# A change to a kernel

A Trainium2 kernel in raw Bass. Each change is traced through the code before it is run; then its result is given, and at the end why.

## The reference

~~~python
import numpy as np
import jax
import jax.numpy as jnp
def _softmax(x, axis=-1):
    return jax.nn.softmax(x, axis=axis)
def _gelu(x):
    return jax.nn.gelu(x, approximate=True)
def _silu(x):
    return jax.nn.silu(x)
def _sigmoid(x):
    return jax.nn.sigmoid(x)
def _layernorm(x, axis=-1, eps=1e-05):
    m = jnp.mean(x, axis=axis, keepdims=True)
    v = jnp.var(x, axis=axis, keepdims=True)
    return (x - m) / jnp.sqrt(v + eps)
def _scatter_add(tgt, idx, src, axis=0):
    return tgt.at[idx].add(src)
def _segment_sum(src, seg, n):
    return jax.ops.segment_sum(src, seg, n)
kernel_name = 'mk_seq_preln_d1_jaxref_r4_f49497'
def setup_inputs(seed: int=0):
    np.random.seed(seed)
    _w = jnp.asarray
    def _L0_attn_setup():
        import jax, jax.numpy as jnp
        import numpy as np
        D_MODEL = 512
        GN_EPS = 1e-05
        key = jax.random.key(seed)
        ks = jax.random.split(key, 6)
        B, T, D = (4, 512, D_MODEL)
        s = 1.0 / np.sqrt(D)
        return {'x': jax.random.normal(ks[0], (B, T, D), dtype=jnp.float32), 'Wr': jax.random.normal(ks[1], (D, D), dtype=jnp.float32) * s, 'Wk': jax.random.normal(ks[2], (D, D), dtype=jnp.float32) * s, 'Wv': jax.random.normal(ks[3], (D, D), dtype=jnp.float32) * s, 'Wo': jax.random.normal(ks[4], (D, D), dtype=jnp.float32) * s, 'decay': jnp.ones((D,), dtype=jnp.float32) * 0.99, 'gn_weight': jnp.ones((D,), dtype=jnp.float32), 'gn_bias': jnp.zeros((D,), dtype=jnp.float32)}
    _L0_attn_in = _L0_attn_setup()
    def _L0_ffn_setup():
        import jax, jax.numpy as jnp
        import numpy as np
        E = 64
        K = 4
        H = 512
        I = 384
        C = 64
        B, S = (1, 512)
        key = jax.random.key(seed)
        ks = jax.random.split(key, 8)
        sh = 1.0 / np.sqrt(H).astype(np.float32)
        si = 1.0 / np.sqrt(I).astype(np.float32)
        return {'x': jax.random.normal(ks[0], (B, S, H), jnp.float32), 'w_router': jax.random.normal(ks[1], (E, H), jnp.float32) * sh, 'w_gate': jax.random.normal(ks[2], (E, H, I), jnp.float32) * sh, 'w_up': jax.random.normal(ks[3], (E, H, I), jnp.float32) * sh, 'w_down': jax.random.normal(ks[4], (E, I, H), jnp.float32) * si, 'w_sh_gate': jax.random.normal(ks[5], (H, I), jnp.float32) * sh, 'w_sh_up': jax.random.normal(ks[6], (H, I), jnp.float32) * sh, 'w_sh_down': jax.random.normal(ks[7], (I, H), jnp.float32) * si}
    _L0_ffn_in = _L0_ffn_setup()
    _d = {'L0_attn_x': _L0_attn_in['x'], 'L0_attn_Wr': _L0_attn_in['Wr'], 'L0_attn_Wk': _L0_attn_in['Wk'], 'L0_attn_Wv': _L0_attn_in['Wv'], 'L0_attn_Wo': _L0_attn_in['Wo'], 'L0_attn_decay': _L0_attn_in['decay'], 'L0_attn_gn_weight': _L0_attn_in['gn_weight'], 'L0_attn_gn_bias': _L0_attn_in['gn_bias'], 'L0_ffn_w_router': _L0_ffn_in['w_router'], 'L0_ffn_w_gate': _L0_ffn_in['w_gate'], 'L0_ffn_w_up': _L0_ffn_in['w_up'], 'L0_ffn_w_down': _L0_ffn_in['w_down'], 'L0_ffn_w_sh_gate': _L0_ffn_in['w_sh_gate'], 'L0_ffn_w_sh_up': _L0_ffn_in['w_sh_up'], 'L0_ffn_w_sh_down': _L0_ffn_in['w_sh_down']}
    _x0 = _d['L0_attn_x']
    _d['L0_attn_x'] = jax.random.normal(jax.random.fold_in(jax.random.key(seed), 1), (2, 1024, 512), dtype=_x0.dtype)
    del _x0
    return _d
def reference(L0_attn_x, L0_attn_Wr, L0_attn_Wk, L0_attn_Wv, L0_attn_Wo, L0_attn_decay, L0_attn_gn_weight, L0_attn_gn_bias, L0_ffn_w_router, L0_ffn_w_gate, L0_ffn_w_up, L0_ffn_w_down, L0_ffn_w_sh_gate, L0_ffn_w_sh_up, L0_ffn_w_sh_down):
    def _L0_attn_ref(x, Wr, Wk, Wv, Wo, decay, gn_weight, gn_bias):
        import jax, jax.numpy as jnp
        import numpy as np
        D_MODEL = 512
        GN_EPS = 1e-05
        B, T, D = x.shape
        r = jax.nn.sigmoid(jnp.einsum('btd,ed->bte', x, Wr))
        k = jnp.einsum('btd,ed->bte', x, Wk)
        v = jnp.einsum('btd,ed->bte', x, Wv)
        d = jax.nn.sigmoid(decay)
        log_decay = jnp.log(jnp.clip(d, 1e-07, None))
        pos = jnp.arange(T, dtype=x.dtype)
        scale = jnp.exp(pos[:, None] * log_decay[None, :])
        scaled = k * v / jnp.clip(scale, 1e-10, None)[None]
        state = jnp.cumsum(scaled, axis=1) * scale[None]
        out = r * state
        mean = jnp.mean(out, axis=(1, 2), keepdims=True)
        var = jnp.mean(jnp.square(out - mean), axis=(1, 2), keepdims=True)
        normed = (out - mean) * jax.lax.rsqrt(var + GN_EPS)
        normed = normed * gn_weight + gn_bias
        return jnp.einsum('btd,ed->bte', normed, Wo)
    def _L0_ffn_ref(x, w_router, w_gate, w_up, w_down, w_sh_gate, w_sh_up, w_sh_down):
        import jax, jax.numpy as jnp
        import numpy as np
        E = 64
        K = 4
        H = 512
        I = 384
        C = 64
        B, S = (1, 512)
        b, s, h = x.shape
        xf = x.reshape(-1, h)
        T = xf.shape[0]
        P = T * K
        logits = xf @ w_router.T
        top_vals, top_idx = jax.lax.top_k(logits, K)
        w_tok = jax.nn.softmax(top_vals.astype(jnp.float32), axis=-1)
        e_flat = top_idx.reshape(-1)
        tok_flat = jnp.repeat(jnp.arange(T), K)
        w_flat = w_tok.reshape(-1)
        order = jnp.argsort(e_flat)
        tok_s = tok_flat[order]
        w_s = w_flat[order]
        counts = jnp.zeros((E,), jnp.int32).at[e_flat].add(1)
        offsets = jnp.cumsum(counts) - counts
        pos = offsets[:, None] + jnp.arange(C)[None, :]
        valid = jnp.arange(C)[None, :] < counts[:, None]
        pos_c = jnp.clip(pos, 0, P - 1)
        tok_ec = tok_s[pos_c]
        w_ec = jnp.where(valid, w_s[pos_c], 0.0)
        x_ec = xf[tok_ec]
        g = jax.nn.silu(jnp.einsum('ech,ehi->eci', x_ec, w_gate))
        u = jnp.einsum('ech,ehi->eci', x_ec, w_up)
        y = jnp.einsum('eci,eih->ech', g * u, w_down)
        contrib = (y * w_ec[..., None]).reshape(-1, h)
        combined = jnp.zeros_like(xf).at[tok_ec.reshape(-1)].add(contrib)
        sg = jax.nn.silu(xf @ w_sh_gate)
        su = xf @ w_sh_up
        combined = combined + sg * su @ w_sh_down
        return combined.reshape(b, s, h)
    x = L0_attn_x
    x = x + _L0_attn_ref(_layernorm(x, axis=-1), L0_attn_Wr, L0_attn_Wk, L0_attn_Wv, L0_attn_Wo, L0_attn_decay, L0_attn_gn_weight, L0_attn_gn_bias)
    x = x + _L0_ffn_ref(_layernorm(x, axis=-1), L0_ffn_w_router, L0_ffn_w_gate, L0_ffn_w_up, L0_ffn_w_down, L0_ffn_w_sh_gate, L0_ffn_w_sh_up, L0_ffn_w_sh_down)
    return x
_drawn_inputs = setup_inputs
def setup_inputs(seed=0):
    import zlib
    import numpy as np
    out = dict(_drawn_inputs(seed))
    spreads = {'L0_attn_decay': (0.9900000095367432, 0.2),
     'L0_attn_gn_weight': (1.0, 0.2),
     'L0_attn_gn_bias': (0.0, 0.1)}
    factors = {}
    for name, (base, spread) in spreads.items():
        noise = np.random.default_rng([zlib.crc32(name.encode()), seed]).standard_normal(out[name].shape)
        drawn = base * np.exp(spread * noise) if base else spread * noise
        out[name] = jnp.asarray(drawn.astype(out[name].dtype))
    for name, factor in factors.items():
        out[name] = (out[name] * factor).astype(out[name].dtype)
    return out
~~~

## The kernel

This version passes the check below. Parts that the changes do not touch are left out, as marked.

~~~python
from contextlib import ExitStack
import concourse.bass as bass
from concourse import mybir
F32 = mybir.dt.float32
F32R = mybir.dt.float32r
U32 = mybir.dt.uint32
I32 = mybir.dt.int32
ALU = mybir.AluOpType
ACT = mybir.ActivationFunctionType
AX = mybir.AxisListType
P = 128
SEQS, T, D = 2, 1024, 512
TOKENS = SEQS * T
KC = D // P
TILES = T // P
HALF = 512
STEPS = KC * T // HALF
# ... lines 18 to 20 left out
LN_EPS = 1e-5
SENTINEL, TAKEN = -3.0e38, -3.3e38
NORMS = 2 * TILES + 1
MEMBER = 4096.0
GROUPS = E // 4
W = KC * I
PIECES = 2
ADD = 16
ADDS = 5 * ADD
def moe_block(nc, x, wr, wk, wv, wo, decay, gn_w, gn_b, w_router, w_gate, w_up, w_down,
              sh_gate, sh_up, sh_down, out):
    xw_dram = nc.dram_tensor("xw_dram", [TOKENS, ROW], F32, kind="Internal").ap()
    xt_dram = nc.dram_tensor("xt_dram", [TOKENS // P, P, D], F32, kind="Internal").ap()
    with ExitStack() as ctx:
        def sem(name):
            return ctx.enter_context(nc.semaphore(name))
        def sem2(name):
# ... lines 38 to 44 stand in the diff
        def room(size):
            at = top[0]
            top[0] += size
            return at
        def tile(name, shape, dt=F32, at=None):
            size = 4
            for n in shape[1:]:
                size *= n
            return nc.alloc_sbuf_tensor_at(name, shape, dt, offset=room((size + 31) // 32 * 32) if at is None else at)
        K4 = 4 * T
        ident = tile("ident", [P, P])
# ... lines 56 to 62 stand in the diff
        wo_hi, wo_lo = tile("wo_hi", [P, KC, D], F32R), tile("wo_lo", [P, KC, D], F32R)
        row_w, row_b = tile("row_w", [P, D]), tile("row_b", [P, D])
        w_at = [room(2 * 3 * W * 4) for _ in range(2)]
        w_sb = [tile(f"w_sb{u}", [P, 2, 3, W], at=w_at[u]) for u in range(2)]
        w_hi, w_lo = ([tile(f"{n}_{part}", [P, KC, D], F32R, at=w_at[0] + (3 * side + i) * 2 * K4)
                       for i, n in enumerate(("wr", "wv", "wk"))] for side, part in enumerate(("hi", "lo")))
        x_lo = [tile(f"x_lo{k}", [P, T], F32R, at=w_at[0] + 12 * K4 + k * K4) for k in range(KC)]
        ring_at = w_at[0] + 16 * K4
        RING = 4
        ring = [tile(f"ring{i}", [P, D], at=ring_at + i * 2048) for i in range(RING)]
        assert ring_at + RING * 2048 <= top[0]
        xhi_at = room(4 * K4)
        x_hi = tile("x_hi", [P, KC, T], F32R, at=xhi_at)
        scale_at, inv_at, out_at = room(4 * K4), room(4 * K4), room(8 * K4)
        scale, inv = tile("scale", [P, KC, T], at=scale_at), tile("inv", [P, KC, T], at=inv_at)
# ... lines 78 to 80 left out
        r_sb = [tile(f"r_sb{u}", [P, HALF], at=rx_at + u * 2048) for u in range(2)]
        v_sb = [tile(f"v_sb{u}", [P, HALF], at=vx_at + u * 2048) for u in range(2)]
        state = [tile(f"state{u}", [P, HALF], at=st_at + u * 2048) for u in range(2)]
        carry = tile("carry", [P, KC])
        row = tile("row", [P, D], at=st_at)
        pos_i = tile("pos_i", [P, T], I32, at=st_at)
        xin_at, xn_at, xw_at = room(K4), room(K4), room(K4)
        xin = [tile(f"xin{u}", [P, D], at=xin_at + u * 2048) for u in range(2)]
        xn = [tile(f"xn{u}", [P, D], at=xn_at + u * 2048) for u in range(2)]
        kv = tile("kv", [P, HALF], at=xw_at)
        x2_second = tile("x2_second", [P, TILES, D], at=inv_at)
        x2 = [ring[n % RING] for n in range(TILES)] + [x2_second[:, n, :] for n in range(TILES)]
        xw_spots = [xw_at, xw_at + 2048, vx_at, vx_at + 2048]
        xw_ring = [tile(f"xw_ring{i}", [P, D], at=a) for i, a in enumerate(xw_spots)]
        xw = [xw_ring[n % 4] for n in range(TILES)] + [tile(f"xw{n}", [P, D], at=(xin_at if n < 2 else scale_at) + n * 2048) for n in range(TILES)]
# ... lines 96 to 104 stand in the diff
        grstd, grow = tile("grstd", [P, 1]), tile("grow", [P, 1])
        logits = tile("logits", [P, TILES, E + 4])
        top8 = tile("top8", [P, TILES, 8])
        pick8 = tile("pick8", [P, TILES, 8])
        mask = tile("mask", [P, TILES, E], at=xn_at)
        wgt = tile("wgt", [P, TILES, E], at=xn_at + 2048)
        wsum = tile("wsum", [P, TILES, 1])
        key = tile("key", [E, T], at=xin_at)
        cand = tile("cand", [E, SEQS * C])
        slots = tile("slots", [E, C], )
        bump = tile("bump", [E, C])
        tok2 = tile("tok2", [E, 2, C])
        idx = tile("idx", [P, E], U32)
        pair_idx = tile("pair_idx", [P, E // 2], U32)
        gidx = [tile(f"gidx{u}", [P, 1], U32) for u in range(2)]
# ... lines 120 to 135 left out
        def gate_up(u, e, which):
            return w_sb[u][:, e, which, :].rearrange("p (c n) -> p c n", c=KC)
        def down(u, e):
            return w_sb[u][:, e, 2, :].rearrange("p (c n) -> p c n", c=IC)
        sh_gu = [sh_sb[:, w, :].rearrange("p (c n) -> p c n", c=KC) for w in range(2)]
        sh_dn = sh_sb[:, 2, :].rearrange("p (c n) -> p c n", c=IC)
        def chunk(ap, c, n=KC):
            return ap.rearrange("p (m c) -> p c m", c=n)[:, c, :]
        def need(eng, s, v):
            if not isinstance(v, int) or v > 0:
                eng.wait_ge(s, v)
        dec_in, vectors_in = sem("dec_in"), sem("vectors_in")
        raw_in = [sem(f"raw_in{i}") for i in range(4)]
        router_in = sem("router_in")
        sh_full = sem("sh_full")
        ident_steps = sem("ident_steps")
        const_ready = sem("const_ready")
        setup = sem("setup")
        hi_ready, lo_ready = sem("hi_ready"), sem("lo_ready")
        wo_hi_ready, wo_lo_ready = sem("wo_hi_ready"), sem("wo_lo_ready")
        rows_ready, rows_copied = sem("rows_ready"), sem("rows_copied")
        xin_full, ring_full = sem2("xin_full"), [sem(f"ring_full{i}") for i in range(RING)]
        var_ready, rstd_ready = sem("var_ready"), sem("rstd_ready")
        xn_ready = sem("xn_ready")
        xn_turned = sem("xn_turned")
        xhi_ready, xlo_ready = sem("xhi_ready"), sem("xlo_ready")
        inv_ready = sem("inv_ready")
        r_ready, k_ready, v_ready = sem("r_ready"), sem("k_ready"), sem("v_ready")
        sig_done, vcopy_done = sem("sig_done"), sem("vcopy_done")
        rscaled, vscaled = sem("rscaled"), sem("vscaled")
        kv_done, out_done = sem("kv_done"), sem("out_done")
        dve_seq = sem("dve_seq")
        pool_seq = sem("pool_seq")
        gpart_ready = sem("gpart_ready")
        gmean_ready = sem("gmean_ready")
        stat_done = sem("stat_done")
        outhi_done, outlo_done = sem("outhi_done"), sem("outlo_done")
# ... lines 173 to 201 left out
        class Steps:
            def __init__(self, eng, s):
                self.eng, self.s, self.base, self.n = eng, s, 0, 0
            def then(self, ins, apart=False):
                self.n += 1
                ins.then_inc(self.s, 1)
                self.eng.wait_ge(self.s, self.base + self.n)
                if apart:
                    self.eng.nop(nofuse=True)
# ... lines 211 to 218 left out
        def _(sp):
# ... lines 220 to 244 left out
            sp.dma_start(dec[:, 0, :], decay.rearrange("(p c) -> p c", c=KC)).then_inc(dec_in, 16)
# ... lines 246 to 285 left out
                    load_matrix(j, 0, k)
                load_shared_tile(j)
                for k in range(3):
                    load_matrix(j, 1, k)
        @block.gpsimd
        def _(pool):
            seq = Steps(pool, pool_seq)
            pool.iota(pos_i[:, :], pattern=[[1, T]], base=0, channel_multiplier=0).then_inc(const_ready, 1)
            pool.memset(minus_half[:, :], -0.5)
            pool.memset(ident[:, :], 0.0).then_inc(ident_steps, 1)
            pool.wait_ge(ident_steps, 1)
            pool.affine_select(out=ident[:, :], in_=ident[:, :], compare_op=ALU.not_equal, fill=1.0,
                               base=0, pattern=[[-1, P]], channel_multiplier=1).then_inc(ident_steps, 1)
            norms = [0]
            def powers(count):
# ... lines 301 to 307 stand in the diff
            pool.memset(mean_mat[:, :], 1.0 / P)
            pool.memset(ones[:, :], 1.0).then_inc(const_ready, 1)
            for i in range(3):
                powers(1)
                pool.wait_ge(hi_ready, i + 1)
                pool.tensor_tensor(w_lo[i][:, :, :], raw[i][:, :, :], w_hi[i][:, :, :].bitcast(F32),
                                   ALU.subtract).then_inc(lo_ready, 1)
            powers(2)
            def scale_step(s):
                u, b, c = s % 2, s // STEPS, s % KC
                h = s % STEPS // KC
                t = slice(h * HALF, (h + 1) * HALF)
                pool.wait_ge(vcopy_done, s + 1)
                if b == 0:
                    pool.wait_ge(inv_ready, s + 1)
                pool.tensor_tensor(v_sb[u][:, :], v_sb[u][:, :], inv[:, c, t], ALU.mult).then_inc(vscaled, 1)
                pool.wait_ge(sig_done, s + 1)
                pool.tensor_tensor(r_sb[u][:, :], r_sb[u][:, :], scale[:, c, t], ALU.mult).then_inc(rscaled, 1)
            def out_low(s):
# ... lines 327 to 329 left out
                pool.tensor_tensor(out_lo[:, c, t], r_sb[u][:, :], out_hi[:, c, t].bitcast(F32),
                                   ALU.subtract).then_inc(outlo_done, 1)
            def add_row(n):
                b = n // TILES
                _, full, value = xc_place(n)
                pool.wait_ge(row_ready, b + 1)
                pool.wait_ge(full, value)
                pool.tensor_tensor(x2[n][:, :], x2[n][:, :], row[:, :], ALU.add).then_inc(xrow_done, 1)
            def store_weights(b):
                pool.wait_ge(wgt_ready, b + 1)
                pool.dma_start(xw_dram[b * T:(b + 1) * T, D:ROW].rearrange("(i p) e -> p i e", p=P),
                               wgt[:, :, :]).then_inc(wgt_stored, 16)
            for s in range(STEPS):
                scale_step(s)
                if s < 2:
                    powers(1)
                if s == 1:
                    pool.memset(logits[:, :, E:], SENTINEL)
                    pool.memset(pick8[:, :, TOPK:], SENTINEL)
                    pool.iota(ramp[:, :], pattern=[[-1, T]], base=TOKENS, channel_multiplier=0,
                              allow_small_or_imprecise_dtypes=True).then_inc(const_ready, 1)
                if s:
                    out_low(s - 1)
            powers(1)
# ... lines 354 to 364 stand in the diff
                    out_low(s - 1)
                if s == STEPS + 4:
                    store_weights(0)
# ... lines 368 to 377 stand in the diff
                need(pool, wcol_ready[u], j)
                seq.then(pool.tensor_copy(gidx[u][:, :], pair_idx[:, bass.ds(j * 2 + u, 1)]), apart=True)
                pool.indirect_dma_start(out=xg[u][:, :], out_offset=None, in_=xw_dram[:, :],
                                        in_offset=bass.IndirectOffsetOnAxis(ap=gidx[u][:, :], axis=0),
                                        ).then_inc(xg_full[u], 16)
            def add_group(j):
                n = 0
                for u in range(2):
                    for e, (y, ready) in enumerate(((yA, yA_ready), (yB, yB_ready))):
                        pool.wait_ge(ready[u], j + 1)
                        seq.then(pool.tensor_copy(sidx[e][:, :], idx[0:C, bass.ds(j * 4 + u * 2 + e, 1)]), apart=True)
                        need(pool, added, j * ADDS + n * ADD)
                        pool.nop(nofuse=True)
                        pool.indirect_dma_start(out=out[:, :],
                                                out_offset=bass.IndirectOffsetOnAxis(ap=sidx[e][:, :], axis=0),
                                                in_=y[u][:, :], in_offset=None,
                                                compute_op=ALU.add).then_inc(added, ADD)
# ... lines 395 to 397 left out
                pool.dma_start(out[bass.ds(j * P, P), :], yS[:, :], accum_op=ALU.add).then_inc(added, ADD)
# ... lines 399 to 408 left out
            before = seq.n
            with pool.Fori(1, GROUPS - 1) as j:
                seq.loop(j - 1, 6, before)
# ... lines 412 to 414 left out
            seq.base, seq.n = 0, before + 6 * (GROUPS - 2)
# ... lines 416 to 418 left out
        def _(act):
# ... lines 420 to 427 left out
            def step(s):
                u = s % 2
                act.wait_ge(r_ready, s + 1)
                need(act, outlo_done, s - 1)
# ... lines 432 to 436 left out
                act.activation(r_sb[u][:, :], ps_r[u][:, :], ACT.Sigmoid).then_inc(sig_done, 1)
# ... lines 438 to 443 left out
                act.activation(v_sb[u][:, :], ps_v[u][:, :], ACT.Copy).then_inc(vcopy_done, 1)
# ... lines 445 to 452 left out
            def turned_xw(n):
# ... lines 454 to 460 left out
                if n % TILES == 0:
                    act.wait_ge(outlo_done, (b + 1) * STEPS)
# ... lines 463 to 468 left out
                act.wait_ge(xwT_ready, n + 1)
                act.dma_start(xt_dram[n], xwT[n][:, :, :].rearrange("p c t -> p (c t)")).then_inc(xwT_stored[n % 4], 16)
            def exponentials(b):
                act.wait_ge(diff_ready, b + 1)
                act.activation(wgt[:, :, :], wgt[:, :, :], ACT.Exp).then_inc(exp_done, 1)
            act.wait_ge(dec_in, 16)
            act.activation(dec[:, 1, :], dec[:, 0, :], ACT.Sigmoid).then_inc(setup, 1)
            act.wait_ge(setup, 2)
            act.activation(dec[:, 3, :], dec[:, 2, :], ACT.Ln).then_inc(setup, 1)
            act.wait_ge(setup, 3)
            act.wait_ge(const_ready, 1)
            for c in range(KC):
                act.activation(scale[:, c, :], pos_i[:, :], ACT.Exp, scale=dec[:, 3, c:c + 1]).then_inc(setup, 1)
            for n in range(4):
                turned_x(n)
# ... lines 484 to 489 stand in the diff
            act.activation(row_b[:, :], ps_v[1][:, :], ACT.Copy).then_inc(rows_copied, 1)
            act.wait_ge(vectors_in, 16 * 2)
            act.wait_ge(raw_in[3], 16)
            for c in range(KC):
                act.activation(wo_hi[:, c, :], raw[3][:, c, :], ACT.Copy, scale=gnw_sb[:, c:c + 1]).then_inc(wo_hi_ready, 1)
            for s in range(STEPS):
                step(s)
                if s:
                    out_high(s - 1)
                if s < 4:
                    turned_x(4 + s)
            out_high(STEPS - 1)
            turned_x(TILES)
            for i in range(TILES):
                if i + 1 < TILES:
# ... lines 505 to 516 left out
            def group(j):
# ... lines 518 to 523 left out
                    need(act, u_ready[u], j)
                    act.activation(xT[u][:, :, :], ps_xt[:, :].rearrange("p (c t) -> p c t", c=KC),
                                   ACT.Copy).then_inc(xT_ready[u], 1)
                    silu(u, u)
                silu(2, 0)
                for u in range(2):
                    act.wait_ge(d_ready[u], j + 1)
                    act.wait_ge(wcol_ready[u], j + 1)
                    need(act, added, (j - 1) * ADDS + (2 * u + 1) * ADD)
                    act.activation(yA[u][:, :], ps_d[u][0:C, :], ACT.Copy, scale=wcol[u][0:C, :]).then_inc(yA_ready[u], 1)
                act.wait_ge(d_ready[2], j + 1)
                need(act, added, (j - 1) * ADDS + ADDS)
                act.activation(yS[:, :], ps_d[0][:, :], ACT.Copy).then_inc(yS_ready, 1)
            groups(act, group)
        @block.vector
        def _(dve):
# ... lines 540 to 558 stand in the diff
                x_tile, full, value = xin_place(n)
                dve.wait_ge(full, value)
                row_stats(x_tile)
            def x_norm(n):
                need(dve, xn_turned, n - 1)
                normalise(xin_place(n)[0], xn[n % 2]).then_inc(xn_ready, 1)
            def x_low(n):
                bank_n = n % 2 if n < TILES else 1
                i = n % TILES
                dve.wait_ge(xhi_ready, n + 1)
                if n == TILES:
                    dve.wait_ge(k_ready, STEPS)
                for k in range(KC):
                    t = slice(i * P, (i + 1) * P)
                    ins = dve.tensor_tensor(x_lo[k][:, t], ps_t[bank_n][:, k * P:(k + 1) * P],
                                            x_hi[:, k, t].bitcast(F32), ALU.subtract)
                ins.then_inc(xlo_ready, 1)
# ... lines 576 to 583 stand in the diff
                dve.wait_ge(vscaled, s + 1)
                dve.tensor_tensor(kv[:, :], ps_k[u][:, :], v_sb[u][:, :], ALU.mult).then_inc(kv_done, 1)
                dve.wait_ge(kv_done, s + 1)
                seq.then(dve.tensor_tensor_scan(state[u][:, :], ones[:, :].to_broadcast([P, HALF]), kv[:, :],
                                                0.0 if h == 0 else carry[:, c:c + 1], ALU.mult, ALU.add))
                if h == 0:
                    seq.then(dve.tensor_copy(carry[:, c:c + 1], state[u][:, HALF - 1:HALF]))
                dve.wait_ge(rscaled, s + 1)
                dve.tensor_tensor(r_sb[u][:, :], state[u][:, :], r_sb[u][:, :], ALU.mult).then_inc(out_done, 1)
                dve.wait_ge(out_done, s + 1)
                dve.bn_stats(gstats[:, s % STEPS, :], r_sb[u][:, :]).then_inc(stat_done, 1)
            def partition_mean(b):
                dve.wait_ge(stat_done, (b + 1) * STEPS)
                dve.nop(nofuse=True)
                dve.bn_aggr(gmv[:, :], gstats[:, :, :].rearrange("p a b -> p (a b)")).then_inc(gpart_ready, 1)
            def partition_variance(b):
                dve.wait_ge(gmean_ready, 2 * b + 1)
                dve.wait_ge(gpart_ready, 2 * b + 1)
                seq.then(dve.tensor_copy(gtmp[:, 0:1], ps_mean[:, 0:1]))
                seq.then(dve.tensor_tensor(gtmp[:, 1:2], gmv[:, 0:1], gtmp[:, 0:1], ALU.subtract))
                dve.scalar_tensor_tensor(out=gtmp[:, 2:3], in0=gtmp[:, 1:2], scalar=gtmp[:, 1:2], in1=gmv[:, 1:2],
                                         op0=ALU.mult, op1=ALU.add).then_inc(gpart_ready, 1)
            def sequence_variance(b):
                dve.wait_ge(gmean_ready, 2 * b + 2)
                give_variance(ps_mean[:, 1:2])
            def sequence_row(b):
                seq.then(dve.tensor_copy(grstd[:, :], take_power()[:, :]))
                seq.then(dve.tensor_tensor(grow[:, :], gtmp[:, 0:1], grstd[:, :], ALU.mult))
                if b == 0:
                    dve.wait_ge(rows_copied, 2)
                seq.then(dve.tensor_scalar(row[:, :], row_w[:, :], grow[:, :], None, ALU.mult))
                dve.tensor_tensor(row[:, :], row_b[:, :], row[:, :], ALU.subtract).then_inc(row_ready, 1)
            def residual(n):
                dve.wait_ge(y_ready, n + 1)
                dve.wait_ge(xrow_done, n + 1)
                dve.scalar_tensor_tensor(out=x2[n][:, :], in0=ps_y[n % 4][:, :], scalar=grstd[:, :], in1=x2[n][:, :],
                                         op0=ALU.mult, op1=ALU.add).then_inc(x2_done, 1)
                dve.wait_ge(x2_done, n + 1)
                row_stats(x2[n])
            def second_norm(n):
                if 4 <= n < TILES:
                    dve.wait_ge(xw_turned, n - 3)
                    dve.wait_ge(xw_stored[n % 4], 16)
                normalise(x2[n], xw[n]).then_inc(xw_ready, 1)
            def take_logits(n):
                dve.wait_ge(logit_ready, n + 1)
                dve.tensor_copy(logits[:, n % TILES, 0:E], ps_l[n % 2][:, 0:E]).then_inc(logit_copied, 1)
            def route(b):
                dve.wait_ge(const_ready, 3)
                dve.wait_ge(logit_copied, (b + 1) * TILES)
                for i in range(TILES):
                    dve.max(top8[:, i, :], logits[:, i, 0:E]).then_inc(dve_seq, 1)
                    seq.n += 1
                dve.wait_ge(dve_seq, seq.n)
                seq.then(dve.tensor_copy(pick8[:, :, 0:TOPK], top8[:, :, 0:TOPK]))
# ... lines 639 to 643 left out
                for i in range(TILES):
                    dve.match_replace(logits[:, i, :], pick8[:, i, :], logits[:, i, :], TAKEN).then_inc(dve_seq, 1)
                    seq.n += 1
                dve.wait_ge(dve_seq, seq.n)
                dve.tensor_scalar(mask[:, :, :], logits[:, :, 0:E], TAKEN, None, ALU.is_equal).then_inc(mask_ready, 1)
                seq.then(dve.memset(logits[:, :, E:], SENTINEL))
                yield
                for h in range(2):
                    dve.wait_ge(mask_turned, 2 * b + h + 1)
                    dve.scalar_tensor_tensor(out=key[:, h * HALF:(h + 1) * HALF], in0=ps_t[h][0:E, :], scalar=MEMBER,
                                             in1=ramp[:, h * HALF:(h + 1) * HALF],
                                             op0=ALU.mult, op1=ALU.add).then_inc(keys_made, 1)
                dve.wait_ge(exp_done, b + 1)
                dve.wait_ge(mask_ready, b + 1)
                seq.then(dve.tensor_tensor(wgt[:, :, :], wgt[:, :, :], mask[:, :, :], ALU.mult))
                seq.then(dve.tensor_reduce(wsum[:, :, 0], wgt[:, :, :], AX.X, ALU.add))
                seq.then(dve.reciprocal(wsum[:, :, :], wsum[:, :, :]))
                dve.tensor_tensor(wgt[:, :, :], wgt[:, :, :], wsum[:, :, :].to_broadcast([P, TILES, E]),
                                  ALU.mult).then_inc(wgt_ready, 1)
                yield
                dve.wait_ge(keys_made, 2 * b + 2)
                for k in range(C // 8):
                    best = cand[:, b * C + 8 * k:b * C + 8 * k + 8]
                    seq.then(dve.max(best, key[:, :]))
                    if k < C // 8 - 1:
                        seq.then(dve.match_replace(key[:, :], best, key[:, :], -1.0))
                    yield
            dve.wait_ge(ident_steps, 1)
            x_stats(0)
            for n in range(1, 6):
                x_stats(n)
                x_norm(n - 1)
# ... lines 676 to 684 stand in the diff
            for s in range(STEPS):
                if s + 1 < STEPS:
                    invert(s + 1)
                if s in (1, 2):
                    for c in (2 * s - 2, 2 * s - 1):
                        dve.wait_ge(wo_hi_ready, c + 1)
                        dve.scalar_tensor_tensor(out=wo_lo[:, c, :], in0=raw[3][:, c, :], scalar=gnw_sb[:, c:c + 1],
                                                 in1=wo_hi[:, c, :].bitcast(F32), op0=ALU.mult,
                                                 op1=ALU.subtract).then_inc(wo_lo_ready, 1)
                step(s)
                if s < 4:
                    x_low(4 + s)
                if s < 2:
                    x_stats(6 + s)
                    x_norm(6 + s)
            x_stats(TILES)
            partition_mean(0)
            x_norm(TILES)
            partition_variance(0)
# ... lines 704 to 717 stand in the diff
            routing = route(0)
            for s in range(STEPS, 2 * STEPS):
                step(s)
                for _ in range(1 if s < STEPS + 3 else 2):
                    next(routing, None)
            for _ in routing:
                pass
            partition_mean(1)
# ... lines 726 to 733 stand in the diff
            take_logits(2 * TILES - 1)
            for _ in route(1):
                pass
            seq.then(dve.tensor_scalar(cand[:, C:], cand[:, C:], -float(T), None, ALU.add))
            for k in range(C // 8):
                seq.then(dve.max(slots[:, 8 * k:8 * k + 8], cand[:, :]))
                if k < C // 8 - 1:
                    seq.then(dve.match_replace(cand[:, :], slots[:, 8 * k:8 * k + 8], cand[:, :], -1.0))
            seq.then(dve.tensor_scalar(bump[:, :], slots[:, :], MEMBER, MEMBER, ALU.is_ge, ALU.mult))
            seq.then(dve.tensor_tensor(slots[:, :], slots[:, :], bump[:, :], ALU.subtract))
            for h in range(2):
                dve.tensor_scalar(tok2[:, h, :], slots[:, :], -1.0, float(TOKENS), ALU.mult, ALU.add).then_inc(tok_ready, 1)
            dve.wait_ge(tok_turned, 1)
            dve.tensor_copy(idx[:, :], ps_g[0][:, 0:E]).then_inc(idx_ready, 1)
            dve.tensor_copy(pair_idx[0:C, :], chunk(ps_g[0][0:C, 0:E], 0, 2)).then_inc(idx_ready, 1)
            dve.tensor_copy(pair_idx[C:P, :], chunk(ps_g[0][C:P, 0:E], 1, 2)).then_inc(idx_ready, 1)
            def group(j):
                def gated(n, u):
# ... lines 752 to 754 left out
                    dve.tensor_tensor(gu[n][:, :], sg[n][:, :], ps_u[u][:, 0:I], ALU.mult).then_inc(gu_ready[n], 1)
# ... lines 756 to 759 left out
                def y_odd(u):
# ... lines 761 to 763 left out
                    dve.tensor_scalar(yB[u][:, :], ps_d[u][C:P, :], wcol[u][C:P, :], None, ALU.mult).then_inc(yB_ready[u], 1)
# ... lines 765 to 779 left out
        def _(pe):
# ... lines 781 to 787 left out
            def output_rows():
                pe.wait_ge(vectors_in, 16 * 2)
                pe.wait_ge(raw_in[3], 16)
                for ps, vector in ((ps_r[1], gnw_sb), (ps_v[1], gnb_sb)):
# ... lines 792 to 795 left out
            def step(s):
# ... lines 797 to 805 left out
                for i, (ps, free, ready) in enumerate(((ps_r, sig_done, r_ready), (ps_v, vcopy_done, v_ready),
                                                       (ps_k, kv_done, k_ready))):
                    if s == 0:
                        pe.wait_ge(lo_ready, i + 1)
                    need(pe, free, s - 1)
                    parts = []
                    for k in range(KC):
                        hi, lo = chunk(w_hi[i][:, k, :], c), chunk(w_lo[i][:, k, :], c)
                        parts += [(hi, x_hi[:, k, t]), (hi, x_lo[k][:, t]), (lo, x_hi[:, k, t])]
                    for n, (w, xp) in enumerate(parts):
                        ins = pe.matmul(ps[u][:, :], w, xp, start=(n == 0), stop=(n == len(parts) - 1))
                    ins.then_inc(ready, 1)
            def average(b, n):
                pe.wait_ge(gpart_ready, 2 * b + n + 1)
                pe.matmul(ps_mean[:, n:n + 1], mean_mat[:, :], gmv[:, 0:1] if n == 0 else gtmp[:, 2:3],
# ... lines 821 to 829 stand in the diff
                for c in range(KC):
                    hi, lo = out_hi[:, c, i * P:(i + 1) * P], out_lo[:, c, i * P:(i + 1) * P]
                    parts += [(hi, wo_hi[:, c, :]), (hi, wo_lo[:, c, :]), (lo, wo_hi[:, c, :])]
                for m, (o, w) in enumerate(parts):
                    ins = pe.matmul(ps_y[n % 4][:, :], o, w, start=(m == 0), stop=(m == len(parts) - 1))
                ins.then_inc(y_ready, 1)
            def turn_xw(n):
                b = n // TILES
                bank_n = n % 2 if b else 0
                pe.wait_ge(xw_ready, n + 1)
                if n == 0:
                    pe.wait_ge(xlo_ready, TILES - 1)
                elif b and n < TILES + 2:
                    pe.wait_ge(keys_made, 2)
                else:
                    pe.wait_ge(xwT_ready, n - 1 if b else n)
                for c in range(KC):
                    ins = pe.transpose(ps_t[bank_n][:, c * P:(c + 1) * P], chunk(xw[n][:, :], c), ident[:, :])
                ins.then_inc(xw_turned, 1)
            def router(n):
                pe.wait_ge(xwT_ready, n + 1)
                if n % TILES < 2:
                    pe.wait_ge(kv_done, (n // TILES + 1) * STEPS)
                else:
                    pe.wait_ge(logit_copied, n - 1)
                for c in range(KC):
                    ins = pe.matmul(ps_l[n % 2][:, 0:E], xwT[n][:, c, :], router_sb[:, c, :],
                                    start=(c == 0), stop=(c == KC - 1))
                ins.then_inc(logit_ready, 1)
# ... lines 859 to 862 left out
                for h in range(2):
                    for i in range(TILES // 2):
                        ins = pe.transpose(ps_t[h][0:E, i * P:(i + 1) * P], mask[:, h * (TILES // 2) + i, :], ident[:, :])
                    ins.then_inc(mask_turned, 1)
            pe.wait_ge(ident_steps, 2)
            for n in range(4):
                turn_x(n)
                if n == 2:
                    output_rows()
            for s in range(STEPS):
                step(s)
                if s < 4:
                    turn_x(4 + s)
            turn_x(TILES)
            pe.wait_ge(wo_lo_ready, KC)
# ... lines 878 to 885 stand in the diff
            first_projections(0)
            pe.wait_ge(router_in, 16)
# ... lines 888 to 907 stand in the diff
            pe.wait_ge(idx_ready, 3)
            pe.wait_ge(sh_full, 16 * 3)
            def group(j):
                def weights_in(j, u, k):
                    for n in range(2 * PIECES):
                        pe.wait_ge(w_full[n], j * 96 + 16 * (u * 3 + k + 1))
                def turn_tokens(u):
                    pe.wait_ge(xg_full[u], 16 * (j + 1))
                    if u == 0:
                        need(pe, guT_ready[2], j)
                    else:
                        pe.wait_ge(xT_ready[0], j + 1)
                    for c in range(KC):
                        ins = pe.transpose(ps_xt[:, c * P:(c + 1) * P], chunk(xg[u][:, 0:D], c), ident[:, :])
                    ins.then_inc(xg_turned[u], 1)
# ... lines 923 to 1007 left out
~~~

## The check

Each version is built for the chip and then run in the instruction-level simulator with its race detector on. The run must end, and the outputs must be finite and agree with the reference within bounds. A version can fail by a data race, a semaphore race, a deadlock, NaN or inf, wrong values, a read of memory that it has not written, or a refusal by the build. The simulator fills memory that was never written with NaN and refuses most reads of bytes that still belong to an earlier tile.

## Change 1, to the kernel above

~~~diff
--- before.py
+++ after.py
@@ -38,7 +38,7 @@
             return [sem(f"{name}{u}") for u in range(2)]
         bank = [ctx.enter_context(nc.psum_tensor(f"bank{i}", [P, 512], F32)) for i in range(8)]
         ps_r, ps_k, ps_v, ps_t = bank[0:2], bank[2:4], bank[4:6], bank[6:8]
-        ps_y, ps_l, ps_mean = ps_r + ps_v, ps_k, ps_k[1]
+        ps_y, ps_l, ps_mean = [ps_r[0], ps_v[0], ps_r[1], ps_v[1]], ps_k, ps_k[1]
         ps_g, ps_u, ps_xt, ps_ht, ps_d = bank[0:2], bank[2:4], bank[4], bank[5], bank[6:8]
         start = (nc.sbuf_base + 63) // 64 * 64
         top = [start]
@@ -56,7 +56,7 @@
         mean_mat = tile("mean_mat", [P, P])
         ones = tile("ones", [P, 1])
         minus_half = tile("minus_half", [P, 1])
-        dec = tile("dec", [P, 4, KC])
+        dec = tile("dec", [P, 5, KC])
         gnw_sb, gnb_sb = tile("gnw_sb", [P, KC]), tile("gnb_sb", [P, KC])
         ramp = tile("ramp", [E, T])
         router_sb = tile("router_sb", [P, KC, E])
@@ -96,9 +96,9 @@
         xwT_ring = [tile(f"xwT{i}", [P, KC, P], at=a) for i, a in enumerate((rx_at, rx_at + 2048, vx_at, vx_at + 2048))]
         xwT = [xwT_ring[n % 2] for n in range(TILES)] + [xwT_ring[n % 4] for n in range(TILES)]
         stats = tile("stats", [P, 6])
-        mv = [tile(f"mv{u}", [P, 2]) for u in range(2)]
-        var_eps = [tile(f"var_eps{u}", [P, 1]) for u in range(2)]
-        rstd = [tile(f"rstd{u}", [P, 1]) for u in range(2)]
+        mv = [tile(f"mv{u}", [P, 2]) for u in range(4)]
+        var_eps = [tile(f"var_eps{u}", [P, 1]) for u in range(4)]
+        rstd = [tile(f"rstd{u}", [P, 1]) for u in range(4)]
         gstats = tile("gstats", [P, STEPS, 6])
         gmv = tile("gmv", [P, 2])
         gtmp = tile("gtmp", [P, 4])
@@ -301,7 +301,7 @@
                 for _ in range(count):
                     n = norms[0]
                     pool.wait_ge(var_ready, n + 1)
-                    pool.tensor_tensor(rstd[n % 2][:, :], var_eps[n % 2][:, :], minus_half[:, :],
+                    pool.tensor_tensor(rstd[n % 4][:, :], var_eps[n % 4][:, :], minus_half[:, :],
                                        ALU.pow).then_inc(rstd_ready, 1)
                     norms[0] += 1
             powers(1)
@@ -354,11 +354,13 @@
             out_low(STEPS - 1)
             powers(1)
             add_row(0)
+            add_row(1)
             for i in range(TILES):
+                powers(1)
                 if i + 1 < TILES:
                     powers(1)
-                    add_row(i + 1)
-                powers(1)
+                if i + 2 < TILES:
+                    add_row(i + 2)
             for s in range(STEPS, 2 * STEPS):
                 scale_step(s)
                 if s > STEPS:
@@ -368,10 +370,11 @@
             out_low(2 * STEPS - 1)
             powers(1)
             add_row(TILES)
+            add_row(TILES + 1)
             for n in range(TILES, 2 * TILES):
-                if n + 1 < 2 * TILES:
-                    add_row(n + 1)
                 powers(1)
+                if n + 2 < 2 * TILES:
+                    add_row(n + 2)
             store_weights(1)
             def gather(j, u):
                 need(pool, xg_turned[u], j)
@@ -484,6 +487,9 @@
                 if n < 3:
                     act.wait_ge(raw_in[n], 16)
                     act.activation(w_hi[n][:, :, :], raw[n][:, :, :], ACT.Copy).then_inc(hi_ready, 1)
+            act.wait_ge(setup, 4 + KC)
+            for c in range(KC):
+                act.activation(inv[:, c, :], pos_i[:, :], ACT.Exp, scale=dec[:, 4, c:c + 1]).then_inc(setup, 1)
             act.wait_ge(rows_ready, 1)
             act.activation(row_w[:, :], ps_r[1][:, :], ACT.Copy).then_inc(rows_copied, 1)
             act.wait_ge(rows_ready, 2)
@@ -540,19 +546,19 @@
             seq = Steps(dve, dve_seq)
             norms = [0, 0]
             def give_variance(var):
-                dve.tensor_scalar(var_eps[norms[0] % 2][:, :], var, LN_EPS, None, ALU.add).then_inc(var_ready, 1)
+                dve.tensor_scalar(var_eps[norms[0] % 4][:, :], var, LN_EPS, None, ALU.add).then_inc(var_ready, 1)
                 norms[0] += 1
             def take_power():
                 norms[1] += 1
                 dve.wait_ge(rstd_ready, norms[1])
-                return rstd[(norms[1] - 1) % 2]
+                return rstd[(norms[1] - 1) % 4]
             def row_stats(src):
-                u = norms[0] % 2
+                u = norms[0] % 4
                 seq.then(dve.bn_stats(stats[:, :], src[:, :]))
                 seq.then(dve.bn_aggr(mv[u][:, :], stats[:, :]))
                 give_variance(mv[u][:, 1:2])
             def normalise(src, dst):
-                u = norms[1] % 2
+                u = norms[1] % 4
                 r = take_power()
                 return dve.tensor_scalar(dst[:, :], src[:, :], mv[u][:, 0:1], r[:, :], ALU.subtract, ALU.mult)
             def x_stats(n):
@@ -576,8 +582,7 @@
             def invert(s):
                 c, h = s % KC, s // KC
                 t = slice(h * HALF, (h + 1) * HALF)
-                seq.then(dve.tensor_scalar(inv[:, c, t], scale[:, c, t], 1e-10, None, ALU.max))
-                dve.reciprocal(inv[:, c, t], inv[:, c, t]).then_inc(inv_ready, 1)
+                dve.tensor_scalar(inv[:, c, t], inv[:, c, t], 1e10, None, ALU.min).then_inc(inv_ready, 1)
             def step(s):
                 u, c, h = s % 2, s % KC, s % STEPS // KC
                 dve.wait_ge(k_ready, s + 1)
@@ -676,9 +681,12 @@
                 if n == 1:
                     dve.wait_ge(setup, 1)
                     dve.tensor_scalar(dec[:, 2, :], dec[:, 1, :], 1e-7, None, ALU.max).then_inc(setup, 1)
+                if n == 2:
+                    dve.wait_ge(setup, 3)
+                    dve.tensor_scalar(dec[:, 4, :], dec[:, 3, :], -1.0, None, ALU.mult).then_inc(setup, 1)
                 if n >= 2:
                     x_low(n - 2)
-            dve.wait_ge(setup, 3 + KC)
+            dve.wait_ge(setup, 4 + 2 * KC)
             invert(0)
             x_norm(5)
             dve.wait_ge(const_ready, 2)
@@ -704,14 +712,16 @@
             x_low(TILES)
             sequence_variance(0)
             sequence_row(0)
+            residual(0)
+            x_stats(TILES + 1)
             for i in range(TILES):
+                second_norm(i)
                 if i + 1 < TILES:
-                    x_stats(TILES + 1 + i)
                     x_norm(TILES + 1 + i)
-                residual(i)
-                if i + 1 < TILES:
+                    residual(i + 1)
+                    if i + 2 < TILES:
+                        x_stats(TILES + 2 + i)
                     x_low(TILES + 1 + i)
-                second_norm(i)
                 if i >= 1:
                     take_logits(i - 1)
             take_logits(TILES - 1)
@@ -726,8 +736,10 @@
             partition_variance(1)
             sequence_variance(1)
             sequence_row(1)
+            residual(TILES)
             for n in range(TILES, 2 * TILES):
-                residual(n)
+                if n + 1 < 2 * TILES:
+                    residual(n + 1)
                 second_norm(n)
                 if n > TILES:
                     take_logits(n - 1)
@@ -821,9 +833,10 @@
                           start=True, stop=True).then_inc(gmean_ready, 1)
             def project(n):
                 i, b = n % TILES, n // TILES
-                if i == 0:
-                    pe.wait_ge(outlo_done, (b + 1) * STEPS)
-                    pe.wait_ge(vcopy_done, (b + 1) * STEPS)
+                if i in (0, 4):
+                    pe.wait_ge(outlo_done, b * STEPS + (KC if i == 0 else STEPS))
+                if i < 4:
+                    pe.wait_ge((sig_done, vcopy_done)[i % 2], (b + 1) * STEPS - 1 + i // 2)
                 if i >= 4:
                     pe.wait_ge(x2_done, n - 3)
                 parts = []
@@ -878,8 +891,8 @@
             pe.wait_ge(const_ready, 2)
             def first_projections(b):
                 project(b * TILES)
+                project(b * TILES + 1)
                 average(b, 0)
-                project(b * TILES + 1)
                 average(b, 1)
                 project(b * TILES + 2)
                 project(b * TILES + 3)
@@ -888,20 +901,24 @@
             for i in range(TILES):
                 if i + 1 < TILES:
                     turn_x(TILES + 1 + i)
-                turn_xw(i)
                 if i + 4 < TILES:
                     project(i + 4)
-                router(i)
+                turn_xw(i)
+                if i:
+                    router(i - 1)
+            router(TILES - 1)
             for s in range(STEPS, 2 * STEPS):
                 step(s)
                 if s == STEPS + 1:
                     turn_masks(0)
             first_projections(1)
             for i in range(TILES, 2 * TILES):
-                turn_xw(i)
                 if i + 4 < 2 * TILES:
                     project(i + 4)
-                router(i)
+                turn_xw(i)
+                if i > TILES:
+                    router(i - 1)
+            router(2 * TILES - 1)
             turn_masks(1)
             pe.wait_ge(tok_ready, 2)
             pe.transpose(ps_g[0][:, 0:E], tok2[:, :, :].rearrange("e a s -> e (a s)"), ident[0:E, 0:E]).then_inc(tok_turned, 1)
~~~

### Trace

1. Hunks in order.
 - `ps_y` order becomes r0, v0, r1, v1 (banks 0, 4, 1, 5).
 - `dec` gains a fifth row.
 - `mv`, `var_eps` and `rstd` become four deep, and `powers` indexes `% 4`.
 - Pool's two tails run `add_row` two tiles ahead.
 - ACT writes `inv` with Exp from `dec[:, 4]`, under `setup`.
 - DVE's `% 4` indices follow, and `invert` becomes one min.
 - DVE computes `dec[:, 4]`, and its wait becomes `4 + 2 * KC`.
 - Both DVE residual loops are rotated.
 - `project` has new waits on `outlo_done`, `sig_done` and `vcopy_done`.
 - `first_projections` and PE's two loops are reordered, with `router` one tile late.

2. Does `setup` admit an ambiguous wait? Counts 1 (ACT), 2 (DVE) and 3 (ACT) form a chain. After 3, DVE adds one for `dec[:, 4]` while ACT adds four for `scale`, in either order, giving 8. No printed wait names 4 to 7. ACT's `act.wait_ge(setup, 4 + KC)` is 8 and needs all eight, since the `inv` increments follow that wait. DVE's wait is 12, the full total. Both are exact.

3. Can that chain stall? DVE reaches `if n == 2` after `x_stats(2)` and `x_norm(1)`. `x_norm(1)` needs `rstd_ready` 2, which Pool gives before its first `hi_ready` wait. `setup` 3 comes from ACT before `turned_x(0)`. ACT reaches wait 8 after `turned_x(3)`, which needs `x_norm(3)`, issued at DVE's n = 4. DVE's wait 12 stands after its loop, whose `x_low(3)` needs only `turned_x(3)`. No cycle.

4. `inv` reads `pos_i`, which lies at `st_at` under `state`. Could `state` be written first? `state` is first written in `step(0)`, after DVE's own wait for 12, so all four Exp reads are complete. `raw`'s placement is left out, so overlap with `inv` cannot be settled from that line. Each `raw` is 8192 bytes, and four of them fill exactly the 8·K4 at `out_at`, but this is only consistent, not proof.

5. The values of `inv`. The old code was 1/max(scale, 1e-10). The new code is min(exp(-pos·log d), 1e10), the same function. Decay is about 0.99, so d is about 0.73 and log d about -0.315. At pos 1023 the exponent is about 322, beyond the fp32 limit near 88.7, so Exp gives +inf from roughly position 280 on. `ALU.min` with 1e10 turns +inf into 1e10 before any multiply: `scale_step` waits `inv_ready` at s + 1 for b = 0. No inf - inf or 0·inf occurs, because `scale` never meets the unclamped value. The stated check asks finiteness of the outputs; a stricter per-instruction test would object here. This stays the main risk. The ScalarE page of the Trainium skill lists saturation handling for Exp, which gives at worst +inf, not NaN.

6. Norm order, by number. Gives: x0 to x8 are 0 to 8, the sequence is 9, r0 10, x9 11, r1 12, x10 13, …, r6 22, x15 23, r7 24. Takes: `sequence_row` 9, `second_norm(0)` 10, `x_norm(9)` 11, `second_norm(1)` 12, …, `x_norm(15)` 23, `second_norm(7)` 24. They match. Pool: 1 + 3 + 2 + 2 + 1 gives 0 to 8, one more gives 9, and the loop of 7·2 + 1 gives 10 to 24. For b = 1: sequence 25, then r8 26 and r9 27 before take 26. At most two are live in four slots.

7. `ps_y` reuse. Project 0 waits `sig_done` 7, covering step 6, the last on r0. Project 1 waits `vcopy_done` 7 for v0. Projects 2 and 3 wait 8 for r1 and v1. For b = 1 the values are 15, 15, 16, 16. Projects 4 to 7 wait `x2_done >= n - 3`, which is `residual(n - 4)` on the same bank. `step(8)` overwrites r0 after `router(7)`, whose `xwT_ready` 8 descends from `second_norm(7)`, hence from all eight residuals.

8. Is `outlo_done` 4 enough for project 0? Steps 0 to 3 are h = 0 for c = 0 to 3, so columns 0 to 511, which tiles 0 to 3 read. Tile 4 waits 8. For b = 1 the values are 12 and 16. Pool alone increments it. Sound, and `out_hi` is covered because `out_low` reads it.

9. Deadlock in the b = 0 loop. PE, i = 0: `turn_x(9)` needs `x_norm(9)`; `project(4)` needs `x2_done` 1; `turn_xw(0)` needs `xw_ready` 1. DVE gives `residual(0)`, `second_norm(0)` and `x_norm(9)` first. DVE's `residual(1)` needs `project(1)` and `add_row(1)`, both earlier. `x_low(9)` needs `turn_x(9)`. At i = 1 DVE ends with `take_logits(0)`; PE gives `router(0)` after `turn_xw(1)`, which needs `second_norm(1)`, already issued. At i = 3 `residual(4)` needs `add_row(4)`, placed by Pool after powers r2 and x11. Its ring reload is on SP, whose waits are left out; tile 0's normalisation is long past. At i = 7 `take_logits(6)` meets `router(6)`, and `router(7)` follows the loop.

10. b = 1: at n = 8 DVE issues `residual(9)`, with project 9 already in `first_projections`. `take_logits(8)` at n = 9 needs PE's `router(8)`, after `project(13)` (`x2_done` 10) and `turn_xw(9)`. Both are supplied. Pool's `add_row(10)` follows the power for r8, given before it.

11. Late `router` and the two `xwT` slots of b = 0: writing `xwT[n]` needs `router(n - 2)` done. PE issues it before `turn_xw(n)`, and the Trainium skill's TensorE page says matmuls complete in order, so `xw_turned` n + 1 covers it. `ps_l[n % 2]` keeps its `logit_copied` wait of n - 1.

12. `ps_mean` is bank 3. `average(0, 0)` follows `gpart_ready`, past all `kv` reads. `router(1)` overwrites the bank after `second_norm(1)`, behind `sequence_variance`. Space: `dec` and six tiny tiles add about 224 bytes. The total cannot be formed, since lines are left out.

13. Weighing: orders, counts and banks close on printed lines. The riskiest new access is the Exp into `inv`, overflowing to inf, closed by `ALU.min` at 1e10 before `inv_ready`. A rejection of that transient inf would be the first failure. The forecast is a pass, with E as the alternative.

Verdict before the run: it passes the check (chance of passing: 64 in 100).

### Result

The version produced NaN or inf.

~~~text
NonfiniteError: dt.int32@pos_i_95_set:[[1024, 128], [1, 1024]]_acted has 93928 nonfinite elements, 71.661376953125%
~~~

## Trying a fix

Step 5 found this: its position near 280 agrees with the message's 93928 nonfinite elements, 71.66% of one [128, 1024] `inv` slice written by ACT from `pos_i`. The later min cannot excuse that write. The exponent must be bounded before Exp, on DVE, which already makes `dec[:, 4, :]`.

~~~diff
--- before.py
+++ after.py
@@ -488,7 +488,7 @@
                     act.wait_ge(raw_in[n], 16)
                     act.activation(w_hi[n][:, :, :], raw[n][:, :, :], ACT.Copy).then_inc(hi_ready, 1)
-            act.wait_ge(setup, 4 + KC)
+            act.wait_ge(setup, 4 + 2 * KC)
             for c in range(KC):
-                act.activation(inv[:, c, :], pos_i[:, :], ACT.Exp, scale=dec[:, 4, c:c + 1]).then_inc(setup, 1)
+                act.activation(inv[:, c, :], inv[:, c, :], ACT.Exp).then_inc(setup, 1)
             act.wait_ge(rows_ready, 1)
             act.activation(row_w[:, :], ps_r[1][:, :], ACT.Copy).then_inc(rows_copied, 1)
@@ -687,5 +687,8 @@
                 if n >= 2:
                     x_low(n - 2)
-            dve.wait_ge(setup, 4 + 2 * KC)
+            dve.wait_ge(setup, 4 + KC)
+            for c in range(KC):
+                dve.tensor_scalar(inv[:, c, :], pos_i[:, :], dec[:, 4, c:c + 1], 30.0, ALU.mult, ALU.min).then_inc(setup, 1)
+            dve.wait_ge(setup, 4 + 3 * KC)
             invert(0)
             x_norm(5)
~~~

Exp now sees at most 30, so `inv` stays near 1.1e13 or below and the later min still gives 1e10. `setup` runs 8, then DVE to 12, then ACT to 16, with each wait exact; `turned_x(3)` precedes ACT's wait, so no cycle appears. No space is added. Remaining risks are the int32 read of `pos_i` by DVE, left-out placements under `inv`, and a later fault of the reordered residual loops that the first one hid. Chance of passing: 75 in 100.

The patched version passed the check.

The run confirms that with the exponent bounded at 30 the whole check passes, reordered residual loops included; the patched version was not run on a chip. It cures the fault and keeps ACT's Exp into `inv`. Its waits are wider than the data needs: DVE's products wait for all four `scale` Exps, though they need only `dec[:, 4, :]` and `pos_i`, and ACT's first Exp into `inv` waits for all four products. "on DVE" is a choice: the fault asks only that the bound come before the Exp.

## Why change 1 failed

The check counts "NaN or inf" as a failure without limiting it to the outputs, and the run applied that to one instruction's result. So each Exp needs, at the moment it runs, an argument whose exponential fp32 can hold; a later min on another engine comes too late. Before the change, `ALU.max` with 1e-10 stood ahead of `dve.reciprocal`, so the reciprocal never wrote more than about 1e10 to `inv`.

On a chip harm is unlikely: the Trainium skill's ScalarE page describes out-of-range clamping to ±max, and either that or +inf becomes 1e10 under the min. No run shows it (not run).

The trace in hindsight. Step 5 did the right arithmetic, then dismissed it: "The stated check asks finiteness of the outputs; a stricter per-instruction test would object here." The check's list of failures names "NaN or inf" without that limit, so the printed Exp without a bound was reason enough to forecast this failure. Step 13 repeated the error by calling the access closed by the min, a later instruction on another engine.

The counts of steps 2, 6 and 7 hold on recount: `setup` reaches 8 and then 12, the norm indices match, and the `ps_y` waits are 7, 7, 8, 8 and 15, 15, 16, 16. Step 5 is also right that the clamped function is unchanged, apart from rounding, so the fault lay in the intermediate value. The patched version keeps the new orders and banks and passes, so no second fault was hidden from this check.

To carry over. When a reciprocal of a clamped value is replaced by an exponential clamped afterwards, compare the largest argument of the Exp with about 88.7. If it is larger, bound the argument before the Exp, because the check counts inf in intermediate tiles.
